# A change to a kernel

A Trainium2 kernel in raw Bass. Each change is traced through the code before it is run; then its result is given, and at the end why.

## The inputs

From the reference program:

~~~python
kernel_name = 'mk_audio_tower_d2_tok_audfeat768_r4_840298'
~~~

The reference program's inputs, by name, type and shape:

~~~text
x: float32 [64, 90, 375]
L0_tok_W: float32 [192, 1440]
L0_tok_b: float32 [192]
L0_attn_W_qkv: float32 [192, 576]
L0_attn_b_qkv: float32 [576]
L0_attn_W_out: float32 [192, 192]
L0_attn_b_out: float32 [192]
L0_ffn_gate_w: float32 [8, 192]
L0_ffn_w13: float32 [8, 1024, 192]
L0_ffn_w2: float32 [8, 192, 512]
L0_ffn_norm_w: float32 [8, 192]
L1_attn_norm_w: float32 [4, 192]
L1_attn_norm_b: float32 [4, 192]
L1_attn_in_proj_w: float32 [4, 768, 192]
L1_attn_conv_w: float32 [4, 384, 4]
L1_attn_conv_b: float32 [4, 384]
L1_attn_x_proj_w: float32 [4, 44, 384]
L1_attn_dt_proj_w: float32 [4, 384, 12]
L1_attn_dt_proj_b: float32 [4, 384]
L1_attn_A_log: float32 [4, 384, 16]
L1_attn_D_skip: float32 [4, 384]
L1_attn_out_proj_w: float32 [4, 192, 384]
L1_attn_norm_f_w: float32 [192]
L1_attn_norm_f_b: float32 [192]
L1_ffn_Wg: float32 [8, 192]
L1_ffn_bg: float32 [8]
L1_ffn_W1: float32 [8, 192, 768]
L1_ffn_b1: float32 [8, 768]
L1_ffn_W2: float32 [8, 768, 192]
L1_ffn_b2: float32 [8, 192]
~~~

## The kernel

This version passes the check below. Parts that the changes do not touch are left out, as marked.

~~~python
from contextlib import ExitStack
import numpy as np
import concourse.bass as bass
from concourse import mybir
ALU = mybir.AluOpType
ACT = mybir.ActivationFunctionType
AX = mybir.AxisListType
F32 = mybir.dt.float32
BF16 = mybir.dt.bfloat16
U32 = mybir.dt.uint32
SEQS, CHANNELS, SAMPLES, PATCH = 64, 90, 375, 16
T = SAMPLES // PATCH
N = SEQS * T
CHANNEL_ROWS = -(-CHANNELS // 32) * 32
D = 192
DH = D // 2
CB = 16
CT = CB * T
NC = N // CT
GB = 4
# ... lines 21 to 26 stand in the diff
H0 = 512
H1 = 768
CAP = -(-5 * 2 * N // (4 * E))
LAYERS, DI, DS, DCONV, DTR = 4, 384, 16, 4, 12
DT3 = DI // 128
TAPS = DCONV - 1
SP = CAP // 4
TS = 128
NT = (2 * N + E * (TS - 1)) // TS
# ... lines 36 to 53 left out
class Norm:
    def __init__(self, nc, sb, sem, name, consts, mean_bank, var_bank, rep_bank):
        self.nc, self.consts = nc, consts
# ... lines 57 to 59 left out
        self.inv = sb(name + "_inv", [GT, GC])
# ... lines 61 to 63 left out
        self.summed = sem(name + "_summed")
# ... lines 65 to 68 left out
        self.scaled = sem(name + "_scaled")
# ... lines 70 to 73 left out
    def pe_square(self, pe, n, sq):
# ... lines 75 to 79 left out
        mm.then_inc(self.summed, 1)
# ... lines 81 to 90 left out
    def act_square(self, act, n, sq, xc):
        act.wait_ge(self.centred, n + 1)
        act.activation(sq, xc, ACT.Square).then_inc(self.squared, 1)
    def dve_eps(self, dve, n):
        dve.wait_ge(self.summed, n + 1)
        dve.tensor_scalar(self.ve[:], self.var_bank[0:GT, 0:GC], 1.0, LN_EPS,
                          ALU.mult, ALU.add).then_inc(self.eps_added, 1)
# ... lines 98 to 100 left out
    def dve_invert(self, dve, n):
        dve.wait_ge(self.rooted, n + 1)
        dve.reciprocal(self.inv[:], self.std[:]).then_inc(self.inverted, 1)
# ... lines 104 to 109 left out
def whole_norm(sb, sem, name, banks, consts, src, xc, sq, dst):
    ve = sb(name + "_var_eps", [GT, NG])
    std = sb(name + "_std", [GT, NG])
    inv = sb(name + "_inv", [GT, NG])
    meaned, centred, squared = sem(name + "_meaned"), sem(name + "_centred"), sem(name + "_squared")
    summed, eps_added, rooted = sem(name + "_summed"), sem(name + "_eps_added"), sem(name + "_rooted")
    inverted, spread, scaled = sem(name + "_inverted"), sem(name + "_spread"), sem(name + "_scaled")
# ... lines 117 to 153 left out
def embed(nc, banks, stream, x, tok_w, tok_b, consts, const_srcs, cleared):
    with ExitStack() as ctx:
        sb = lambda name, shape, dt=F32: ctx.enter_context(nc.sbuf_tensor(name, shape, dt))
        sem = ctx.enter_context(Semaphores(nc))
# ... lines 158 to 174 left out
        summed = [sem(f"patch_half{k}_summed") for k in range(2)]
# ... lines 176 to 198 left out
        def _(dve):
            for c in range(NC):
# ... lines 201 to 206 left out
                for q in range(K):
                    for p in range(q * WP, (q + 1) * WP):
                        last = dve.tensor_copy(patches[c % 2][0:CHANNELS, p], signal[:, p])
# ... lines 210 to 234 left out
        def _(act):
            act.wait_ge(b_landed, 16)
            for c in range(NC):
                for k in range(2):
                    act.wait_ge(summed[k], c + 1)
                    act.activation(stream[:, k, c * CT:(c + 1) * CT], banks[k][0:DH, 0:CT], ACT.Identity,
                                   bias=b[:, k:k + 1]).then_inc(stored[k], 1)
def attention(nc, banks, stream, consts, qk_w, qk_b, v_w, v_b, out_w, out_b, rope):
    with ExitStack() as ctx:
        sb = lambda name, shape, dt=F32: ctx.enter_context(nc.sbuf_tensor(name, shape, dt))
        sem = ctx.enter_context(Semaphores(nc))
# ... lines 246 to 253 left out
        sq = sb("at_sq", [DH, 2, N])
        xn = sb("at_xn", [DH, 2, N])
# ... lines 256 to 264 left out
        ex = sb("exps", [GT, 2, 4, GT])
# ... lines 266 to 270 left out
        on_pe, on_dve, on_act, scaled = whole_norm(sb, sem, "at", banks, consts, stream, xc, sq, xn)
# ... lines 272 to 276 left out
        turned = sem("qk_rotated")
# ... lines 278 to 401 left out
        def store_context(act, c, g):
            act.wait_ge(ctx_turned, GC * c + g + 1)
            act.activation(cx[:, :, g * GT:(g + 1) * GT], banks[7][0:DH, 0:2 * GT].rearrange("p (k t) -> p k t", k=2),
                           ACT.Copy).then_inc(ctx_stored, 1)
        @block.scalar
        def _(act):
            on_act(act)
            act.wait_ge(landed, 16 * 7)
            act.wait_ge(scaled, NC)
            with act.Fori(0, NC) as c:
                act.wait_ge(v_summed, GC * c + 1)
                act.activation(xl[:], chunk(xn, c), ACT.Copy).then_inc(copied, 1)
                for j in range(J):
                    act.wait_ge(projected, J * c + j + 1)
                    if j >= 2:
                        act.wait_ge(turned, J * c + j - 1)
                        act.wait_ge(cos_done, J * c + j - 1)
                    act.activation(biased_t[:, j % 2], banks[j % 2][:, 0:CT], ACT.Identity, bias=bqk[:, j:j + 1]).then_inc(biased, 1)
                for u in range(U + 4):
                    if u < U:
# ... lines 422 to 424 left out
                        act.activation(ex[:, u % 2], sx[:, u % 2], ACT.Exp).then_inc(exped, 1)
                    if 1 <= u <= U:
# ... lines 427 to 430 left out
                        act.activation(pt[:, v % 2].rearrange("p a b -> p (a b)"), banks[2 + v % 2][0:GT, 0:4 * GT], ACT.Copy).then_inc(exps_stored, 1)
# ... lines 432 to 434 left out
        def _(dve):
# ... lines 436 to 439 left out
            with dve.Fori(0, NC) as c:
                dve.wait_ge(mixed, U * c + 1)
                for j in range(J):
                    b = j % 2
                    dve.wait_ge(turned, J * c + j + 1)
                    dve.tensor_tensor(t2[:, b], banks[2 + b][:, 0:CT], cos_sin[:, 1], ALU.mult).then_inc(sin_done, 1)
                    dve.wait_ge(sin_done, J * c + j + 1)
                    dve.wait_ge(cos_done, J * c + j + 1)
                    if j < QT:
                        for i in range(4):
                            q = slice(32 * i, 32 * i + 32)
                            last = dve.tensor_tensor(qm[q, 4 * j + i], t1[q, b], t2[q, b], ALU.add)
                    else:
                        last = dve.tensor_tensor(kt[:, j - QT], t1[:, b], t2[:, b], ALU.add)
                    last.then_inc(roped, 1)
                for g in range(GC):
                    dve.wait_ge(v_summed, GC * c + g + 2)
                    dve.tensor_tensor(va[:, g, :, 0:HD], banks[4 + g][0:GT, 0:D].rearrange("p (h d) -> p h d", h=HEADS),
                                      bv[:].rearrange("p (h d) -> p h d", h=HEADS), ALU.add).then_inc(v_stored, 1)
                def norm_context(g):
                    dve.wait_ge(mixed, U * c + QT * (g + 1) + 1)
                    heads = banks[6][0:GT, 0:HEADS * (HD + 1)].rearrange("p (h d) -> p h d", h=HEADS)
                    dve.reciprocal(rec[:].unsqueeze(2), heads[:, :, HD:HD + 1]).then_inc(inverted, 1)
                    dve.wait_ge(inverted, GC * c + g + 1)
                    if g >= 1:
                        dve.wait_ge(ctx_turned, GC * c + g)
                    dve.tensor_tensor(cn[:], heads[:, :, 0:HD], rec[:].unsqueeze(2).broadcast_to([GT, HEADS, HD]),
                                      ALU.mult).then_inc(normed, 1)
                for u in range(U):
# ... lines 469 to 472 left out
                    dve.scalar_tensor_tensor(sm[:, b], banks[b][0:GT, 0:4 * GT].rearrange("p (i t) -> p i t", i=4), HD ** -0.5,
                                             consts["mask"][:].unsqueeze(1).broadcast_to([GT, 4, GT]),
                                             ALU.mult, ALU.add).then_inc(masked, 1)
                    dve.wait_ge(masked, U * c + u + 1)
                    dve.tensor_reduce(mx[:, b], sm[:, b], AX.X, ALU.max).then_inc(maxed, 1)
                    if u >= 5 and (u - 5) % QT == 0:
                        norm_context((u - 5) // QT)
                for g in range((U - 1 - 5) // QT + 1, GC):
                    norm_context(g)
                for m in range(2):
# ... lines 483 to 529 stand in the diff
        chosen_ready = sem("chosen_ready")
# ... lines 531 to 536 stand in the diff
        eps_added = sem("row_eps_added")
        rooted = sem("rows_rooted")
        scaled = sem("rows_scaled")
# ... lines 540 to 546 stand in the diff
            sp.dma_start(gw[:], gate_w).then_inc(landed, 16)
            if gate_b is not None:
                sp.dma_start(gb[:], gate_b).then_inc(landed, 16)
        all_landed = 16 if gate_b is None else 32
# ... lines 551 to 589 stand in the diff
        def _(dve):
            steps = [0]
            def then(instruction):
# ... lines 593 to 640 stand in the diff
                while shift < E:
                    dve.tensor_copy(upto[1 - u][:, 0:shift], upto[u][:, 0:shift])
                    then(dve.tensor_tensor(upto[1 - u][:, shift:E], upto[u][:, shift:E], upto[u][:, 0:E - shift], ALU.add))
                    shift, u = 2 * shift, 1 - u
                dve.tensor_tensor(past_e[:], upto[u][0:1].unsqueeze(1).broadcast_to([1, NT, E]),
                                  consts["counting"][0:1].unsqueeze(2).broadcast_to([1, NT, E]), ALU.is_le)
                then(dve.tensor_tensor(need[:], upto[u][:], need[:], ALU.subtract))
                dve.tensor_reduce(tile_f[:], past_e[:], AX.X, ALU.add)
                then(dve.tensor_scalar(base[:], need[:], float(TS), None, ALU.mult))
# ... lines 650 to 656 stand in the diff
                    dve.tensor_tensor(picked[1][k][:], kept[:], is_k[k][:], ALU.mult)
                last = dve.tensor_tensor(picked[2][k][:], sel[:], is_k[k][:], ALU.mult)
            then(last)
            for k in range(2):
                dve.tensor_reduce(slot_k[:, :, k], picked[0][k][:], AX.X, ALU.add)
                if gated:
                    dve.tensor_reduce(kept_k[:, :, k], picked[1][k][:], AX.X, ALU.add)
                last = dve.tensor_reduce(exp_k[:, :, k], picked[2][k][:], AX.X, ALU.add)
            then(last)
            if gated:
                then(dve.tensor_tensor(past[:], slot_k[:], consts["own_rows"][:], ALU.subtract))
                then(dve.tensor_tensor(past[:], past[:], kept_k[:], ALU.mult))
                dve.tensor_tensor(target_f[:], past[:], consts["own_rows"][:], ALU.add)
                then(dve.tensor_tensor(source_f[:], slot_k[:], kept_k[:], ALU.mult))
                then(dve.tensor_copy(target[:], target_f[:]))
                dve.tensor_copy(r["source"][:], source_f[:])
                then(dve.tensor_tensor(exp_k[:], exp_k[:], kept_k[:], ALU.mult))
# ... lines 674 to 680 stand in the diff
                then(dve.tensor_reduce(ms[:], sq[:], AX.X, ALU.add))
                dve.tensor_scalar(ms[:], ms[:], 4.0 / D, RMS_EPS, ALU.mult, ALU.add).then_inc(eps_added, 1)
# ... lines 683 to 705 stand in the diff
    with ExitStack() as ctx:
        sb = lambda name, shape, dt=F32: ctx.enter_context(nc.sbuf_tensor(f"moe0_{name}", shape, dt))
        sem = ctx.enter_context(Semaphores(nc, "moe0_"))
        wi = [sb(f"expert_in{u}", [DH, 2, 2 * H0]) for u in range(2)]
        wo = [sb(f"expert_out{u}", [128, tiles, D]) for u in range(2)]
        nw = sb("expert_norms", [DH, E, 2])
        rows = [sb(f"slot_rows{u}", [SP, CG, D]) for u in range(2)]
# ... lines 713 to 719 left out
        turned, inputs_ready = sem("slots_turned"), sem("slot_inputs_ready")
# ... lines 721 to 723 left out
        written = [sem(f"results{u}_written") for u in range(2)]
# ... lines 725 to 729 left out
        def _(sp):
            sp.dma_start(nw[:], norm_w).then_inc(norms_landed, 16)
            for e in range(E):
# ... lines 733 to 735 left out
                sp.dma_start(rows[u][:], rows_of(slots, e)).then_inc(rows_landed[u], 16)
# ... lines 737 to 739 left out
        def _(pe):
            def turn(e):
                pe.wait_ge(rows_landed[e % 2], 16 * (e // 2 + 1))
                for k in range(2):
# ... lines 744 to 748 left out
                    mm.then_inc(turned, 1)
# ... lines 750 to 837 left out
def tiled_experts(nc, banks, consts, slots, results, tiles_of, w, weights_landed):
    tiles = H1 // 128
    with ExitStack() as ctx:
        sb = lambda name, shape, dt=F32: ctx.enter_context(nc.sbuf_tensor(f"moe1_{name}", shape, dt))
        sem = ctx.enter_context(Semaphores(nc, "moe1_"))
# ... lines 843 to 846 left out
        rows, xt = two("slot_rows", [TS, D]), two("slot_inputs", [DH, 2, TS])
        hid, ys = two("tile_hidden", [128, tiles, TS]), two("tile_results", [TS, D])
        rows_landed = [sem(f"slot_rows{u}_landed") for u in range(2)]
        turned, inputs_ready = sem("slots_turned"), sem("slot_inputs_ready")
# ... lines 851 to 853 left out
        written = [sem(f"results{u}_written") for u in range(2)]
        block = ctx.enter_context(nc.Block())
        FIRST = 4
# ... lines 857 to 914 left out
        def _(act):
            def inputs(t, u):
                act.wait_ge(turned, t + 1)
                act.activation(xt[u][:].rearrange("p k t -> p (k t)"), banks[4 + u][0:DH, 0:2 * TS], ACT.Copy).then_inc(inputs_ready, 1)
            def body(t, u, half):
                for part, hs in enumerate((range(FIRST), range(FIRST, tiles))):
# ... lines 921 to 923 left out
                    for h in hs:
                        last = act.activation(hid[u][:, h], banks[2 * u + part][:, h % FIRST * TS:(h % FIRST + 1) * TS], ACT.Gelu, bias=bi[u][:, h:h + 1])
                    last.then_inc(hid_ready, 1)
# ... lines 927 to 931 left out
        def _(dve):
# ... lines 933 to 935 left out
            def stage_in(t, u, e):
# ... lines 937 to 940 left out
                dve.tensor_scalar(wi[u][:].unsqueeze(1), w["in"][:, bass.ds(e, 1)], 1.0, None, ALU.mult).then_inc(in_staged, 1)
            def stage_out(t, u, e):
                if not (known(t) and t < 2):
                    dve.wait_ge(second_summed, t)
                dve.tensor_scalar(wo[u][:].unsqueeze(1), w["out"][:, bass.ds(e, 1)], 1.0, None, ALU.mult).then_inc(out_staged, 1)
            def keep(t, u, half):
                e = expert_of(t)
                dve.wait_ge(second_summed, t + 2)
                if not (known(t) and t < 2):
                    dve.wait_ge(written[u], 16 * half)
                dve.tensor_tensor(ys[u][:].unsqueeze(1), banks[6 + u][:, 0:D].unsqueeze(1), w["b_out"][:, bass.ds(e, 1)], ALU.add).then_inc(results_stored, 1)
# ... lines 952 to 962 left out
            stage_out(0, 0, e)
            over_tiles(dve, body)
            keep(NT - 1, (NT - 1) % 2, (NT - 1) // 2)
def combine(nc, tag, banks, consts, stream, r, results, out=None):
# ... lines 967 to 974 stand in the diff
        written = sem("out_written")
# ... lines 976 to 996 stand in the diff
                        dve.wait_ge(step, steps)
                last.then_inc(combined, 1)
# ... lines 999 to 1024 stand in the diff
        sem = ctx.enter_context(Semaphores(nc))
        in_p = sb("layer_in", [DH, 2 * 2 * DI + 4])
        in_w = in_p[:, 0:4 * DI].rearrange("p (k e) -> p k e", k=2)
        norm_w, norm_b = in_p[:, 4 * DI:4 * DI + 2], in_p[:, 4 * DI + 2:4 * DI + 4]
# ... lines 1029 to 1039 left out
        sq = sb("ss_sq", [DH, 2, CT])
        xn = sb("ss_xn", [DH, 2, CT])
# ... lines 1042 to 1056 left out
        DEEP = 4
# ... lines 1058 to 1100 left out
        gated = sem("y_gated_ready")
# ... lines 1102 to 1136 left out
        def _(pe):
# ... lines 1138 to 1230 left out
            last = NC * LAYERS - 1
# ... lines 1232 to 1235 left out
        def _(act):
# ... lines 1237 to 1240 left out
            def affine(n, l):
# ... lines 1242 to 1244 left out
                for k in range(2):
                    last = act.activation(un[:, k], xn[:, k], ACT.Identity, bias=norm_b[:, k:k + 1], scale=norm_w[:, k:k + 1])
# ... lines 1247 to 1258 left out
            def first_tap(n, d):
# ... lines 1260 to 1262 left out
                act.activation(conv[:, d].rearrange("p (b t) -> p b t", t=T), padded[:, d, :, 0:T], ACT.Identity,
                               bias=conv_b[:, d:d + 1], scale=conv_w[:, d, 0:1]).then_inc(tap0, 1)
# ... lines 1265 to 1312 left out
            def states(n, l, c):
# ... lines 1314 to 1319 left out
                for s in range(DS):
# ... lines 1321 to 1324 left out
                    for d in range(DT3):
                        last = act.activation(da[:, s % DEEP, d, :, 1:], dt[:, c % 2, d].rearrange("p (b t) -> p b t", t=T)[:, :, 1:],
# ... lines 1327 to 1338 left out
        def _(dve):
# ... lines 1340 to 1351 left out
            def split_bc(n, c):
# ... lines 1353 to 1355 left out
                summed = banks[6][0:2 * DS, 0:CT]
# ... lines 1357 to 1403 left out
            def add_mixed(n, c):
                dve.wait_ge(out_summed, n + 2)
                for k in range(2):
                    last = dve.tensor_tensor(resid[:, k, c * CT:(c + 1) * CT], resid[:, k, c * CT:(c + 1) * CT],
                                             banks[6 + k][0:DH, 0:CT], ALU.add)
                last.then_inc(added, 1)
            def feed(n, c, s):
# ... lines 1411 to 1416 left out
                dve.tensor_tensor(dbx[:, s % DEEP].rearrange("p (d t) -> p d t", d=DT3), dtx[:, c % 2],
                                  banks[3 + s % 2][:, 0:CT].unsqueeze(1).broadcast_to([128, DT3, CT]), ALU.mult).then_inc(fed, 1)
            def states(n, l, c):
                for s in range(DS):
# ... lines 1421 to 1429 left out
                    dve.tensor_tensor_scan(hs[:, s % DEEP], da[:, s % DEEP].rearrange("p d b t -> p (d b t)"), dbx[:, s % DEEP], 0.0,
                                           ALU.mult, ALU.add).then_inc(scanned, 1)
# ... lines 1432 to 1442 left out
            last = NC * LAYERS - 1
# ... lines 1444 to 1446 left out
        def _(pool):
            def gate(n, c):
                pool.wait_ge(skipped, DT3 * (n + 1) + 1)
                pool.wait_ge(z_silued, n + 1)
                pool.tensor_tensor(yg[:], yg[:], zs[:, c % 2], ALU.mult).then_inc(gated, 1)
            def states(n, l, c):
                for s in range(DS):
# ... lines 1454 to 1458 left out
                    pool.tensor_tensor(prod[:, s % DEEP].rearrange("p (d t) -> p d t", d=DT3),
                                       hs[:, s % DEEP].rearrange("p (d t) -> p d t", d=DT3),
                                       cs[:, s % DEEP].unsqueeze(1).broadcast_to([128, DT3, CT]), ALU.mult).then_inc(produced, 1)
# ... lines 1462 to 1465 left out
def normalise_tokens(nc, tag, banks, consts, src, dst):
    with ExitStack() as ctx:
        sb = lambda name, shape, dt=F32: ctx.enter_context(nc.sbuf_tensor(f"{tag}_{name}", shape, dt))
        sem = ctx.enter_context(Semaphores(nc, tag + "_"))
        xc, sq = sb("nt_xc", [DH, 2, N]), sb("nt_sq", [DH, 2, N])
        on_pe, on_dve, on_act, _ = whole_norm(sb, sem, "nt", banks, consts, src, xc, sq, dst)
# ... lines 1472 to 1475 left out
def add_last_norm(nc, banks, consts, stream, resid, last_wb):
    with ExitStack() as ctx:
        sb = lambda name, shape, dt=F32: ctx.enter_context(nc.sbuf_tensor(name, shape, dt))
        sem = ctx.enter_context(Semaphores(nc))
        xc, sq, xn = sb("ln_xc", [DH, 2, N]), sb("ln_sq", [DH, 2, N]), sb("ln_xn", [DH, 2, N])
        wb = sb("ln_wb", [DH, 2, 2])
        wb_landed, affined = sem("last_wb_landed"), sem("last_affined")
        on_pe, on_dve, on_act, scaled = whole_norm(sb, sem, "ln", banks, consts, resid, xc, sq, xn)
# ... lines 1484 to 1490 left out
        def _(dve):
            on_dve(dve)
            dve.wait_ge(scaled, NC)
            dve.wait_ge(wb_landed, 16)
            for k in range(2):
                dve.tensor_scalar(xn[:, k], xn[:, k], wb[:, 0, k:k + 1], wb[:, 1, k:k + 1], ALU.mult, ALU.add).then_inc(affined, 1)
# ... lines 1497 to 1504 stand in the diff
    for h in range(4):
        for i in range(0, HD, 2):
            rotate[32 * h + i + 1, 32 * h + i] = -1.0
            rotate[32 * h + i, 32 * h + i + 1] = 1.0
    seq = np.arange(GT) // T
    freq = (1.0 / 10000.0 ** (np.arange(0, HD, 2, dtype=f) / f(HD))).astype(f)
    angle = np.arange(T, dtype=f)[:, None] * freq[None]
    angle = np.concatenate([angle, angle], -1).T
    rope = np.zeros((128, 2, CB, T), f)
    for h in range(4):
        rope[32 * h:32 * h + HD, 0] = np.cos(angle)[:, None]
        rope[32 * h:32 * h + HD, 1] = np.sin(angle)[:, None]
# ... lines 1517 to 1525 stand in the diff
        sb = lambda name, shape, dt=F32: ctx.enter_context(nc.sbuf_tensor(name, shape, dt))
        psum = ctx.enter_context(nc.psum_tensor("banks", [128, 8, 512], F32))
        banks = [psum[:, b] for b in range(8)]
        stream = sb("stream", [DH, 2, N])
        consts = {name: sb("const_" + name, shape, dt) for name, (shape, dt) in CONSTS.items()}
# ... lines 1531 to 1544 left out
            return show(stream[:])
        attention(nc, banks, stream, consts, a["qk_w"], a["qk_b"], a["v_w"], a["v_b"], a["attn_out_w"], a["attn_out_b"], a["rope"])
        if probe == "attn":
            return show(stream[:])
        with ExitStack() as inner:
# ... lines 1550 to 1556 stand in the diff
            combine(nc, "combine0", banks, consts, stream, r, results0)
        if probe == "moe0":
            return show(stream[:])
        with ExitStack() as inner:
            resid = inner.enter_context(nc.sbuf_tensor("resid", [DH, 2, N], F32))
# ... lines 1562 to 1566 left out
        with ExitStack() as inner:
            isb = lambda name, shape, dt=F32: inner.enter_context(nc.sbuf_tensor("moe1_" + name, shape, dt))
            xn = isb("x", [DH, 2, N])
# ... lines 1570 to 1573 left out
            weights_landed = inner.enter_context(nc.semaphore("moe1_weights_landed"))
            load_experts(nc, w, weights_landed, a["moe1_in"], a["moe1_b_in"], a["moe1_out"], a["moe1_b_out"])
            normalise_tokens(nc, "norm1", banks, consts, stream, xn)
            route(nc, "route1", banks, consts, stream, xn, a["gate1_w"], a["gate1_b"], r, slots1, tiles_of, None)
# ... lines 1578 to 1585 stand in the diff
    return w.reshape(n, 128, *w.shape[1:]).swapaxes(0, 1)
def laid_out(i):
    a, a["rope"] = constants()
    a["x"] = i["x"]
# ... lines 1590 to 1610 left out
    flat = lambda w: tiles(w, DT3).reshape(128, -1)
    a["ss_conv"] = np.stack([np.concatenate([flat(m["conv_w"][l]), flat(m["conv_b"][l]), flat(m["dt_proj_b"][l]), flat(x_w[l].T)], 1)
                             for l in range(LAYERS)])
    a["ss_dt_w"] = m["dt_proj_w"].transpose(0, 2, 1)
    a["ss_out"] = np.stack([np.concatenate([flat(m["D_skip"][l]), flat(m["out_proj_w"][l].T)], 1) for l in range(LAYERS)])
# ... lines 1616 to 1622 stand in the diff
    a["moe1_b_out"] = np.tile(i["L1_ffn_b2"], (TS, 1, 1))
    return {name: np.ascontiguousarray(v) for name, v in a.items()}
def kernel(**inputs):
    import concourse.bacc as bacc
# ... lines 1627 to 1634 left out
~~~

## The check

Each version is built for the chip and then run in the instruction-level simulator with its race detector on. The run must end, and the outputs must be finite and agree with the reference within bounds. A version can fail by a data race, a semaphore race, a deadlock, NaN or inf, wrong values, a read of memory that it has not written, or a refusal by the build. The simulator fills memory that was never written with NaN and refuses most reads of bytes that still belong to an earlier tile. The race detector takes semaphore waits and drains, with what follows from them, as order. Queue order serves between TensorE's matmuls and transposes, except in the row-tile case below; on another engine it does not order a compute instruction's write after an earlier compute instruction's read, whatever the distance. It also counts as data races, when nothing orders them, two engines on one PSUM bank and 32-partition quadrant, reads included; two matmuls from different row tiles of one tiling mode into one bank and quadrant; and two Pool instructions in which different Q7 cores both read or both write the same 16 partitions, the cores being counted from each operand's start partition. A wait on an engine's compute instruction covers its earlier compute instructions. Most reads of SBUF or PSUM bytes last written under another tensor's name are refused, padding included.

## Change 1, to the kernel above

~~~diff
--- before.py
+++ after.py
@@ -21,6 +21,9 @@
 GT = GB * T
 NG = N // GT
 GC = CT // GT
+RT = 128
+RG = -(-N // RT)
+RQ = 3
 HEADS, HD = 12, 16
 QT = 3
 E = 8
@@ -483,47 +486,51 @@
                     dve.wait_ge(out_summed, 2 * c + m + 1)
                     half = stream[:, m, bass.ds(c * CT, CT)]
                     dve.scalar_tensor_tensor(half, banks[4 + m][0:DH, 0:CT], bo[:, m:m + 1], half, ALU.add, ALU.add).then_inc(added, 1)
+def tokens(g):
+    return slice(g * RT, min(N, (g + 1) * RT))
+def size(g):
+    return tokens(g).stop - tokens(g).start
 def route(nc, tag, banks, consts, stream, xn, gate_w, gate_b, r, slots, tiles_of, capacity):
     with ExitStack() as ctx:
         sb = lambda name, shape, dt=F32: ctx.enter_context(nc.sbuf_tensor(f"{tag}_{name}", shape, dt))
         sem = ctx.enter_context(Semaphores(nc, tag + "_"))
         gw = sb("gate_w", [DH, 2, E])
-        gb = sb("gate_b", [GT, E])
-        lg = sb("logits", [GT, NG, E])
-        top = sb("top_values", [GT, NG, 8])
-        ti = sb("top_indices", [GT, NG, 8], U32)
-        tf = sb("top_indices_f", [GT, NG, 2])
-        is_k = [sb(f"is_expert{k}", [GT, NG, E]) for k in range(2)]
-        chosen = sb("chosen", [GT, NG, E])
-        less = sb("logits_less_max", [GT, NG, E])
-        ex = sb("logit_exps", [GT, NG, E])
-        sel = sb("chosen_exps", [GT, NG, E])
-        total = sb("exp_total", [GT, NG])
-        inv = sb("exp_total_inverse", [GT, NG])
-        pre = [sb(f"group_prefix{u}", [GT, NG, E]) for u in range(2)]
-        place = sb("place_in_expert", [GT, NG, E])
-        slot = sb("slot_in_expert", [GT, NG, E])
-        kept = sb("kept", [GT, NG, E])
-        picked = [[sb(f"{what}_of_expert{k}", [GT, NG, E]) for k in range(2)] for what in ("slot", "kept", "exp")]
-        slot_k = sb("slot_k", [GT, NG, 2])
-        kept_k = sb("kept_k", [GT, NG, 2])
-        exp_k = sb("exp_k", [GT, NG, 2])
-        past = sb("slot_less_own_row", [GT, NG, 2])
-        target_f = sb("target_f", [GT, NG, 2])
-        source_f = sb("source_f", [GT, NG, 2])
-        target = sb("scatter_rows", [GT, NG, 2], U32)
+        gb = sb("gate_b", [RT, E])
+        lg = sb("logits", [RT, RG, E])
+        top = sb("top_values", [RT, RG, 8])
+        ti = sb("top_indices", [RT, RG, 8], U32)
+        tf = sb("top_indices_f", [RT, RG, 2])
+        is_k = [sb(f"is_expert{k}", [RT, RG, E]) for k in range(2)]
+        chosen = sb("chosen", [RT, RG, E])
+        less = sb("logits_less_max", [RT, RG, E])
+        ex = sb("logit_exps", [RT, RG, E])
+        sel = sb("chosen_exps", [RT, RG, E])
+        total = sb("exp_total", [RT, RG])
+        inv = sb("exp_total_inverse", [RT, RG])
+        pre = [sb(f"group_prefix{u}", [RT, RG, E]) for u in range(2)]
+        place = sb("place_in_expert", [RT, RG, E])
+        slot = sb("slot_in_expert", [RT, RG, E])
+        kept = sb("kept", [RT, RG, E])
+        picked = [[sb(f"{what}_of_expert{k}", [RT, RG, E]) for k in range(2)] for what in ("slot", "kept", "exp")]
+        slot_k = sb("slot_k", [RT, RG, 2])
+        kept_k = sb("kept_k", [RT, RG, 2])
+        exp_k = sb("exp_k", [RT, RG, 2])
+        past = sb("slot_less_own_row", [RT, RG, 2])
+        target_f = sb("target_f", [RT, RG, 2])
+        source_f = sb("source_f", [RT, RG, 2])
+        target = sb("scatter_rows", [RT, RG, 2], U32)
         if capacity is None:
-            more = sb("tile_begun", [GT, E, NT])
-            need = sb("tiles_needed", [GT, E])
-            upto = [sb(f"tiles_upto{u}", [GT, E]) for u in range(2)]
-            base = sb("expert_base", [GT, E])
+            more = sb("tile_begun", [RT, E, NT])
+            need = sb("tiles_needed", [RT, E])
+            upto = [sb(f"tiles_upto{u}", [RT, E]) for u in range(2)]
+            base = sb("expert_base", [RT, E])
             past_e = sb("tile_past_expert", [1, NT, E])
             tile_f = sb("tile_expert_f", [1, NT])
         else:
-            sq = sb("row_squares", [GT, NG, D])
-            ms = sb("row_square_sum", [GT, NG])
-            root = sb("row_root", [GT, NG])
-            rinv = sb("row_root_inverse", [GT, NG])
+            sq = sb("row_squares", [RT, RG, D])
+            ms = sb("row_square_sum", [RT, RG])
+            root = sb("row_root", [RT, RG])
+            rinv = sb("row_root_inverse", [RT, RG])
         landed = sem("gate_landed")
         logits_summed = sem("logits_summed")
         step = sem("routing_step")
@@ -531,6 +538,7 @@
         counted = sem("chosen_counted")
         less_ready = sem("logits_less_max_ready")
         exped = sem("logits_exped")
+        pad_zeroed = sem("row_padding_zeroed")
         row_turned = sem("row_turned")
         row_stored = sem("row_stored")
         squared = sem("rows_squared")
@@ -540,7 +548,7 @@
         targets_ready = sem("targets_ready")
         scattered = sem("rows_scattered")
         block = ctx.enter_context(nc.Block())
-        last_of = lambda tile, k: tile[:, :, k:k + 1].broadcast_to([GT, NG, E])
+        last_of = lambda tile, k: tile[:, :, k:k + 1].broadcast_to([RT, RG, E])
         gated = capacity is not None
         @block.sync
         def _(sp):
@@ -551,39 +559,41 @@
         @block.tensor
         def _(pe):
             pe.wait_ge(landed, all_landed)
-            for g in range(NG):
+            for g in range(RG):
                 for k in range(2):
-                    mm = pe.matmul(banks[0][0:GT, g * E:(g + 1) * E], xn[:, k, g * GT:(g + 1) * GT], gw[:, k], start=(k == 0), stop=(k == 1))
+                    mm = pe.matmul(banks[0][0:size(g), g * E:(g + 1) * E], xn[:, k, tokens(g)], gw[:, k], start=(k == 0), stop=(k == 1))
             mm.then_inc(logits_summed, 1)
             def turn(n):
-                g = n % NG
+                g = n % RG
                 if n >= 4:
                     pe.wait_ge(row_stored, n - 3)
                 for k in range(2):
-                    mm = pe.transpose(banks[4 + n % 4][0:GT, k * DH:(k + 1) * DH], (xn if n < NG else stream)[:, k, g * GT:(g + 1) * GT],
+                    mm = pe.transpose(banks[4 + n % 4][0:size(g), k * DH:(k + 1) * DH], (xn if n < RG else stream)[:, k, tokens(g)],
                                       consts["ident"][0:DH, 0:DH])
                 mm.then_inc(row_turned, 1)
-            for n in range(NG):
+            for n in range(RG):
                 turn(n)
             pe.wait_ge(chosen_ready, 1)
             flat = chosen[:].rearrange("p g e -> p (g e)")
-            pe.matmul(banks[1][0:GT, 0:NG * E], consts["before"][:], flat, start=True, stop=True)
-            pe.matmul(banks[2][0:GT, 0:NG * E], consts["ones"][0:GT, 0:GT], flat, start=True, stop=True).then_inc(counted, 1)
-            for n in range(NG, 2 * NG):
+            pe.matmul(banks[1][0:RT, 0:RG * E], consts["before"][:], flat, start=True, stop=True)
+            pe.matmul(banks[2][0:RT, 0:RG * E], consts["ones"][0:RT, 0:RT], flat, start=True, stop=True).then_inc(counted, 1)
+            for n in range(RG, 2 * RG):
                 turn(n)
         @block.scalar
         def _(act):
-            for n in range(2 * NG):
+            for n in range(2 * RG):
                 act.wait_ge(row_turned, n + 1)
-                rows = r["x_rows"] if n < NG else r["stream_rows"]
-                act.activation(rows[:, n % NG], banks[4 + n % 4][0:GT, 0:D], ACT.Copy).then_inc(row_stored, 1)
+                rows = r["x_rows"] if n < RG else r["stream_rows"]
+                m = size(n % RG)
+                act.activation(rows[0:m, n % RG], banks[4 + n % 4][0:m, 0:D], ACT.Copy).then_inc(row_stored, 1)
                 if n == 7:
                     act.wait_ge(less_ready, 1)
                     act.activation(ex[:], less[:], ACT.Exp).then_inc(exped, 1)
-                if n == NG - 1 and gated:
-                    act.wait_ge(row_stored, NG)
+                if n == RG - 1 and gated:
+                    act.wait_ge(row_stored, RG)
+                    act.wait_ge(pad_zeroed, 1)
                     act.activation(sq[:], r["x_rows"][:], ACT.Square).then_inc(squared, 1)
-                if n == NG + 3 and gated:
+                if n == RG + 3 and gated:
                     act.wait_ge(eps_added, 1)
                     act.activation(root[:], ms[:], ACT.Sqrt).then_inc(rooted, 1)
         @block.vector
@@ -593,48 +603,56 @@
                 steps[0] += 1
                 instruction.then_inc(step, 1)
                 dve.wait_ge(step, steps[0])
+            pad = slice(size(RG - 1), RT)
+            dve.memset(r["x_rows"][pad, RG - 1], 0.0).then_inc(pad_zeroed, 1)
+            then(dve.memset(lg[pad, RG - 1], 0.0))
             dve.wait_ge(landed, all_landed)
             dve.wait_ge(logits_summed, 1)
-            summed = banks[0][0:GT, 0:NG * E].rearrange("p (g e) -> p g e", e=E)
-            if gate_b is None:
-                then(dve.tensor_copy(lg[:], summed))
-            else:
-                then(dve.tensor_tensor(lg[:], summed, gb[:].unsqueeze(1).broadcast_to([GT, NG, E]), ALU.add))
-            for g in range(NG):
+            for rows, gs in ((slice(0, RT), slice(0, RG - 1)), (slice(0, size(RG - 1)), slice(RG - 1, RG))):
+                summed = banks[0][rows, gs.start * E:gs.stop * E].rearrange("p (g e) -> p g e", e=E)
+                if gate_b is None:
+                    last = dve.tensor_copy(lg[rows, gs], summed)
+                else:
+                    bias = gb[rows].unsqueeze(1).broadcast_to([rows.stop, gs.stop - gs.start, E])
+                    last = dve.tensor_tensor(lg[rows, gs], summed, bias, ALU.add)
+            then(last)
+            for g in range(RG):
                 last = dve.max(top[:, g], lg[:, g])
             then(last)
             dve.tensor_tensor(less[:], lg[:], last_of(top, 0), ALU.subtract).then_inc(less_ready, 1)
-            for g in range(NG):
+            for g in range(RG):
                 last = dve.max_index(ti[:, g], top[:, g], lg[:, g])
             then(last)
             then(dve.tensor_copy(tf[:], ti[:, :, 0:2]))
-            names = consts["counting"][:, 0:E].unsqueeze(1).broadcast_to([GT, NG, E])
+            names = consts["counting"][:, 0:E].unsqueeze(1).broadcast_to([RT, RG, E])
             dve.tensor_tensor(is_k[0][:], names, last_of(tf, 0), ALU.is_equal)
             then(dve.tensor_tensor(is_k[1][:], names, last_of(tf, 1), ALU.is_equal))
-            dve.tensor_tensor(chosen[:], is_k[0][:], is_k[1][:], ALU.add).then_inc(chosen_ready, 1)
+            then(dve.tensor_tensor(chosen[:], is_k[0][:], is_k[1][:], ALU.add))
+            dve.memset(chosen[pad, RG - 1], 0.0).then_inc(chosen_ready, 1)
             dve.wait_ge(chosen_ready, 1)
             dve.wait_ge(exped, 1)
             then(dve.tensor_tensor(sel[:], ex[:], chosen[:], ALU.mult))
             then(dve.tensor_reduce(total[:], (sel if gated else ex)[:], AX.X, ALU.add))
+            then(dve.memset(total[pad, RG - 1:RG], 1.0))
             then(dve.reciprocal(inv[:], total[:]))
             dve.wait_ge(counted, 1)
-            totals = banks[2][0:GT, 0:NG * E].rearrange("p (g e) -> p g e", e=E)
+            totals = banks[2][0:RT, 0:RG * E].rearrange("p (g e) -> p g e", e=E)
             dve.memset(pre[0][:, 0:1], 0.0)
-            then(dve.tensor_copy(pre[0][:, 1:NG], totals[:, 0:NG - 1]))
+            then(dve.tensor_copy(pre[0][:, 1:RG], totals[:, 0:RG - 1]))
             shift, u = 1, 0
-            while shift < NG:
+            while shift < RG:
                 dve.tensor_copy(pre[1 - u][:, 0:shift], pre[u][:, 0:shift])
-                then(dve.tensor_tensor(pre[1 - u][:, shift:NG], pre[u][:, shift:NG], pre[u][:, 0:NG - shift], ALU.add))
+                then(dve.tensor_tensor(pre[1 - u][:, shift:RG], pre[u][:, shift:RG], pre[u][:, 0:RG - shift], ALU.add))
                 shift, u = 2 * shift, 1 - u
-            within = banks[1][0:GT, 0:NG * E].rearrange("p (g e) -> p g e", e=E)
+            within = banks[1][0:RT, 0:RG * E].rearrange("p (g e) -> p g e", e=E)
             then(dve.tensor_tensor(place[:], pre[u][:], within, ALU.add))
             if gated:
                 then(dve.tensor_scalar(kept[:], place[:], float(capacity), None, ALU.is_lt))
                 starts = consts["expert_starts"][:].unsqueeze(1)
             else:
-                then(dve.tensor_tensor(base[:].unsqueeze(1), pre[u][:, NG - 1:NG], totals[:, NG - 1:NG], ALU.add))
-                then(dve.tensor_tensor(more[:], base[:].unsqueeze(2).broadcast_to([GT, E, NT]),
-                                       consts["tile_starts"][:].unsqueeze(1).broadcast_to([GT, E, NT]), ALU.is_gt))
+                then(dve.tensor_tensor(base[:].unsqueeze(1), pre[u][:, RG - 1:RG], totals[:, RG - 1:RG], ALU.add))
+                then(dve.tensor_tensor(more[:], base[:].unsqueeze(2).broadcast_to([RT, E, NT]),
+                                       consts["tile_starts"][:].unsqueeze(1).broadcast_to([RT, E, NT]), ALU.is_gt))
                 then(dve.tensor_reduce(need[:], more[:], AX.X, ALU.add))
                 then(dve.tensor_copy(upto[0][:], need[:]))
                 shift, u = 1, 0
@@ -650,7 +668,7 @@
                 then(dve.tensor_scalar(tile_f[:], tile_f[:], float(E - 1), None, ALU.min))
                 dve.tensor_copy(tiles_of[:], tile_f[:])
                 starts = base[:].unsqueeze(1)
-            then(dve.tensor_tensor(slot[:], place[:], starts.broadcast_to([GT, NG, E]), ALU.add))
+            then(dve.tensor_tensor(slot[:], place[:], starts.broadcast_to([RT, RG, E]), ALU.add))
             for k in range(2):
                 dve.tensor_tensor(picked[0][k][:], slot[:], is_k[k][:], ALU.mult)
                 if gated:
@@ -674,7 +692,7 @@
             else:
                 dve.tensor_copy(r["source"][:], slot_k[:])
                 then(dve.tensor_copy(target[:], slot_k[:]))
-            then(dve.tensor_tensor(r["weights"][:], exp_k[:], inv[:].unsqueeze(2).broadcast_to([GT, NG, 2]), ALU.mult))
+            then(dve.tensor_tensor(r["weights"][:], exp_k[:], inv[:].unsqueeze(2).broadcast_to([RT, RG, 2]), ALU.mult))
             if gated:
                 then(dve.tensor_tensor(r["weight_sum"][:].unsqueeze(2), r["weights"][:, :, 0:1], r["weights"][:, :, 1:2], ALU.add))
                 dve.wait_ge(squared, 1)
@@ -683,23 +701,23 @@
                 dve.wait_ge(rooted, 1)
                 then(dve.reciprocal(rinv[:], root[:]))
                 then(dve.tensor_scalar(rinv[:], rinv[:], 2.0, None, ALU.mult))
-                for q in range(NC):
-                    gs = slice(q * GC, (q + 1) * GC)
-                    last = dve.tensor_tensor(sq[:, gs], r["x_rows"][:, gs], rinv[:, gs].unsqueeze(2).broadcast_to([GT, GC, D]), ALU.mult)
+                for q in range(RG // RQ):
+                    gs = slice(q * RQ, (q + 1) * RQ)
+                    last = dve.tensor_tensor(sq[:, gs], r["x_rows"][:, gs], rinv[:, gs].unsqueeze(2).broadcast_to([RT, RQ, D]), ALU.mult)
                     last.then_inc(scaled, 1)
             dve.wait_ge(step, steps[0])
             dve.sem_inc(targets_ready, 1)
         @block.gpsimd
         def _(pool):
             pool.wait_ge(targets_ready, 1)
-            pool.wait_ge(row_stored, NG)
-            for g in range(NG):
-                if gated and g % GC == 0:
-                    pool.wait_ge(scaled, g // GC + 1)
+            pool.wait_ge(row_stored, RG)
+            for g in range(RG):
+                if gated and g % RQ == 0:
+                    pool.wait_ge(scaled, g // RQ + 1)
                 for k in range(2):
-                    pool.indirect_dma_start(slots, bass.IndirectOffsetOnAxis(target[:, g, k:k + 1], 0),
-                                            (sq if gated else r["x_rows"])[:, g], None).then_inc(scattered, 16)
-            pool.wait_ge(scattered, 16 * 2 * NG)
+                    pool.indirect_dma_start(slots, bass.IndirectOffsetOnAxis(target[0:size(g), g, k:k + 1], 0),
+                                            (sq if gated else r["x_rows"])[0:size(g), g], None).then_inc(scattered, 16)
+            pool.wait_ge(scattered, 16 * 2 * RG)
 def gated_experts(nc, banks, consts, slots, results, w_in, w_out, norm_w):
     CG = CAP // SP
     tiles = H0 // 128
@@ -967,8 +985,8 @@
     with ExitStack() as ctx:
         sb = lambda name, shape, dt=F32: ctx.enter_context(nc.sbuf_tensor(f"{tag}_{name}", shape, dt))
         sem = ctx.enter_context(Semaphores(nc, tag + "_"))
-        got = sb("gathered", [GT, NG, 2, D])
-        gathered = [[sem(f"gathered{k}_{g}") for k in range(2)] for g in range(NG)]
+        got = sb("gathered", [RT, RG, 2, D])
+        gathered = [[sem(f"gathered{k}_{g}") for k in range(2)] for g in range(RG)]
         step = sem("combine_step")
         combined = sem("rows_combined")
         turned = sem("combined_turned")
@@ -976,21 +994,22 @@
         block = ctx.enter_context(nc.Block())
         @block.gpsimd
         def _(pool):
-            for g in range(NG):
+            for g in range(RG):
                 for k in range(2):
-                    pool.indirect_dma_start(got[:, g, k], None, results, bass.IndirectOffsetOnAxis(r["source"][:, g, k:k + 1], 0)).then_inc(gathered[g][k], 16)
+                    pool.indirect_dma_start(got[0:size(g), g, k], None, results, bass.IndirectOffsetOnAxis(r["source"][0:size(g), g, k:k + 1], 0)).then_inc(gathered[g][k], 16)
         @block.vector
         def _(dve):
             steps = 0
-            for g in range(NG):
-                rows = r["stream_rows"][:, g]
+            for g in range(RG):
+                m = size(g)
+                rows = r["stream_rows"][0:m, g]
                 if "weight_sum" in r:
-                    dve.scalar_tensor_tensor(rows, r["x_rows"][:, g], r["weight_sum"][:, g:g + 1], rows, ALU.mult, ALU.add).then_inc(step, 1)
+                    dve.scalar_tensor_tensor(rows, r["x_rows"][0:m, g], r["weight_sum"][0:m, g:g + 1], rows, ALU.mult, ALU.add).then_inc(step, 1)
                     steps += 1
                     dve.wait_ge(step, steps)
                 for k in range(2):
                     dve.wait_ge(gathered[g][k], 16)
-                    last = dve.scalar_tensor_tensor(rows, got[:, g, k], r["weights"][:, g, k:k + 1], rows, ALU.mult, ALU.add)
+                    last = dve.scalar_tensor_tensor(rows, got[0:m, g, k], r["weights"][0:m, g, k:k + 1], rows, ALU.mult, ALU.add)
                     if k == 0:
                         last.then_inc(step, 1)
                         steps += 1
@@ -999,26 +1018,31 @@
         if out is None:
             @block.tensor
             def _(pe):
-                for g in range(NG):
+                for g in range(RG):
                     pe.wait_ge(combined, g + 1)
                     for k in range(2):
-                        mm = pe.transpose(banks[g // GC + 4 * k][0:DH, (g % GC) * GT:(g % GC + 1) * GT],
-                                          r["stream_rows"][:, g, k * DH:(k + 1) * DH], consts["ident"][0:GT, 0:GT])
+                        m = size(g)
+                        mm = pe.transpose(banks[g // RQ + 4 * k][0:DH, (g % RQ) * RT:(g % RQ) * RT + m],
+                                          r["stream_rows"][0:m, g, k * DH:(k + 1) * DH], consts["ident"][0:m, 0:m])
                     mm.then_inc(turned, 1)
             @block.scalar
             def _(act):
-                for c in range(NC):
-                    act.wait_ge(turned, GC * (c + 1))
+                for q in range(RG // RQ):
+                    act.wait_ge(turned, RQ * (q + 1))
+                    first, last = q * RQ * RT, min(N, (q + 1) * RQ * RT)
                     for k in range(2):
-                        act.activation(stream[:, k, c * CT:(c + 1) * CT], banks[c + 4 * k][0:DH, 0:CT], ACT.Copy)
+                        act.activation(stream[:, k, first:last], banks[q + 4 * k][0:DH, 0:last - first], ACT.Copy)
         else:
             @block.sync
             def _(sp):
-                for q in range(NC):
-                    sp.wait_ge(combined, GC * (q + 1))
-                    sp.dma_start(out.rearrange("b t d -> (b t) d").rearrange("(g p) d -> p g d", p=GT)[:, q * GC:(q + 1) * GC],
-                                 r["stream_rows"][:, q * GC:(q + 1) * GC]).then_inc(written, 16)
-                sp.wait_ge(written, 16 * NC)
+                flat = out.rearrange("b t d -> (b t) d")
+                for q in range(RG // RQ):
+                    sp.wait_ge(combined, RQ * (q + 1))
+                    whole = range(q * RQ, min(RG - 1, (q + 1) * RQ))
+                    sp.dma_start(flat[whole.start * RT:whole.stop * RT].rearrange("(g p) d -> p g d", p=RT),
+                                 r["stream_rows"][:, whole.start:whole.stop]).then_inc(written, 16)
+                sp.dma_start(flat[tokens(RG - 1)], r["stream_rows"][0:size(RG - 1), RG - 1]).then_inc(written, 16)
+                sp.wait_ge(written, 16 * (RG // RQ + 1))
 def state_space(nc, banks, consts, resid, params_in, params_conv, dt_w, params_out, a_log):
     with ExitStack() as ctx:
         sb = lambda name, shape, dt=F32: ctx.enter_context(nc.sbuf_tensor(name, shape, dt))
@@ -1497,8 +1521,8 @@
                 dve.wait_ge(affined, k + 1)
                 dve.tensor_tensor(stream[:, k], stream[:, k], xn[:, k], ALU.add)
 CONSTS = {"mean": ([DH, DH], F32), "ident": ([128, 128], F32), "ones": ([128, 128], F32), "rotate": ([128, 128], F32),
-          "mask": ([GT, GT], F32), "before": ([GT, GT], F32), "counting": ([GT, NT], F32), "tile_starts": ([GT, NT], F32),
-          "expert_starts": ([GT, E], F32), "own_rows": ([GT, NG, 2], F32)}
+          "mask": ([GT, GT], F32), "before": ([RT, RT], F32), "counting": ([RT, NT], F32), "tile_starts": ([RT, NT], F32),
+          "expert_starts": ([RT, E], F32), "own_rows": ([RT, RG, 2], F32)}
 def constants():
     f = np.float32
     rotate = np.zeros((128, 128), f)
@@ -1517,9 +1541,9 @@
     return {
         "mean": np.full((DH, DH), 1.0 / D, f), "ident": np.eye(128, dtype=f), "ones": np.ones((128, 128), f), "rotate": rotate,
         "mask": np.where(seq[:, None] == seq[None], 0.0, MASKED).astype(f),
-        "before": np.triu(np.ones((GT, GT), f), 1), "counting": np.tile(np.arange(NT, dtype=f), (GT, 1)),
-        "tile_starts": np.tile(np.arange(NT, dtype=f) * TS, (GT, 1)), "expert_starts": np.tile(np.arange(E, dtype=f) * CAP, (GT, 1)),
-        "own_rows": (E * CAP + np.arange(2 * N, dtype=f)).reshape(NG, GT, 2).swapaxes(0, 1),
+        "before": np.triu(np.ones((RT, RT), f), 1), "counting": np.tile(np.arange(NT, dtype=f), (RT, 1)),
+        "tile_starts": np.tile(np.arange(NT, dtype=f) * TS, (RT, 1)), "expert_starts": np.tile(np.arange(E, dtype=f) * CAP, (RT, 1)),
+        "own_rows": (E * CAP + np.arange(2 * RG * RT, dtype=f)).reshape(RG, RT, 2).swapaxes(0, 1),
         "part_rows": np.tile(np.eye(2 * DS, dtype=f), (3, 1))}, rope.reshape(128, 2, CT)
 def audio_tower(nc, a, out, probe=None):
     with ExitStack() as ctx:
@@ -1550,7 +1574,7 @@
             isb = lambda name, shape, dt=F32: inner.enter_context(nc.sbuf_tensor("moe0_" + name, shape, dt))
             xf = isb("x", [DH, 2, N])
             r = routed_rows(isb)
-            r["weight_sum"] = isb("weight_sum", [GT, NG])
+            r["weight_sum"] = isb("weight_sum", [RT, RG])
             normalise_tokens(nc, "norm0", banks, consts, stream, xf)
             route(nc, "route0", banks, consts, stream, xf, a["gate0_w"], None, r, slots0, None, CAP)
             gated_experts(nc, banks, consts, slots0, results0, a["moe0_in"], a["moe0_out"], a["moe0_norm"])
@@ -1578,8 +1602,8 @@
             tiled_experts(nc, banks, consts, slots1, results1, tiles_of, w, weights_landed)
             combine(nc, "combine1", banks, consts, stream, r, results1, out)
 def routed_rows(sb):
-    return {"x_rows": sb("x_rows", [GT, NG, D]), "stream_rows": sb("stream_rows", [GT, NG, D]),
-            "weights": sb("pair_weights", [GT, NG, 2]), "source": sb("gather_rows", [GT, NG, 2], U32)}
+    return {"x_rows": sb("x_rows", [RT, RG, D]), "stream_rows": sb("stream_rows", [RT, RG, D]),
+            "weights": sb("pair_weights", [RT, RG, 2]), "source": sb("gather_rows", [RT, RG, 2], U32)}
 def halves(w):
     return w.reshape(2, DH, *w.shape[1:]).swapaxes(0, 1)
 def tiles(w, n):
@@ -1616,7 +1640,7 @@
     a["ss_a_log"] = np.stack([flat(w) for w in m["A_log"]], 1)
     a["last_wb"] = np.stack([halves(m["norm_f_w"]), halves(m["norm_f_b"])], 1)
     a["gate1_w"] = halves(i["L1_ffn_Wg"].T)
-    a["gate1_b"] = np.tile(i["L1_ffn_bg"], (GT, 1))
+    a["gate1_b"] = np.tile(i["L1_ffn_bg"], (RT, 1))
     a["moe1_in"] = np.stack([halves(w) for w in i["L1_ffn_W1"]], 1)
     a["moe1_out"] = np.stack([tiles(w, H1 // 128) for w in i["L1_ffn_W2"]], 1)
     a["moe1_b_in"] = np.stack([tiles(b, H1 // 128) for b in i["L1_ffn_b1"]], 1)
~~~

### Trace

1. Hunks in order.
   - Constants `RT`, `RG`, `RQ`.
   - Helpers `tokens`, `size`; route tensors go from [GT, NG, ..] to [RT, RG, ..].
   - New semaphore `pad_zeroed`; `last_of` shape.
   - Route PE: logits in bank 0, turns in banks 4 to 7, counts in banks 1 and 2.
   - Route ACT: row copies, Exp at n 7, Square at `RG - 1`, Sqrt at `RG + 3`.
   - Route DVE: memsets of `x_rows`, `lg`, `chosen`, `total`; split logit copy; prefix; scaling by `RQ`.
   - Pool scatter with `size(g)` rows.
   - `combine`: gathers, DVE rows, transposes to banks `g // RQ + 4 * k`, ACT copy to `stream`, output DMAs.
   - Constants, `weight_sum`, `routed_rows`, `gate1_b`.

2. Numbers. T = 375 // 16 = 23, N = 1472, CT = 368, NC = 4, GT = 92, NG = 16. RG = 12; groups 0 to 10 hold 128 tokens and group 11 holds 1408 to 1472, 64 tokens. `RG // RQ` = 4 exactly. `pad` = 64:128. Free sizes fall from 16 to 12 groups, so the space per partition shrinks and no sum is needed.

3. Logits. For g = 0 the output is banks[0][0:128, 0:8], for g = 5 columns 40:48, for g = 11 [0:64, 88:96]. Each group closes its two matmuls before the next `start`, so clearing the bank's bits harms no open sum (the Trainium skill, PSUM page, says bits are cleared and data kept). Does DVE read bank 0 rows 64:128 of columns 88:96, never written here? The pair loop reads [0:128, 0:88] and [0:64, 88:96]. It does not. The bias is `gb[0:128]` over 11 groups, then `gb[0:64]` over one; `gate1_b` is tiled to RT rows.

4. `lg[pad, 11]` is zeroed by a memset inside `then`, so its step wait precedes `max`. The copies write other partitions or columns of `lg`, and `then(last)` covers both of them. All 128 rows of `lg` are initialised when `max` reads.

5. Pad rows through the top-2. `lg` is 0, top 0, `less` 0, exp 1. Could ties in `max_index` yield an odd index? Whatever index results, `is_k` is 0 or 1 by comparison, and `chosen[pad, 11]` is set to zero after `then` of the add. PE waits `chosen_ready` 1, posted by that memset, which stands behind the completed add. Counts in banks 1 and 2 therefore exclude pad tokens. Both matmuls have K = 128, M = 128, 96 columns; `before` is [128,128] and `ones` is big enough.

6. Does a zero denominator make inf? `sel` pad = 1 * 0 = 0, so the gated `total` is 0 there. `then(dve.memset(total[pad, RG - 1:RG], 1.0))` stands between the waited reduce and the reciprocal. Closed. In the ungated route `total` would be 8 and also becomes 1. `exp_k` in the pad is 0, weights 0.

7. Prefix: pre[0][:, 0:1] zero, 1:12 from totals 0:11. Shifts 1, 2, 4, 8 take `u` 0,1,0,1,0, ending in pre[0]. At shift 8, 8:12 adds 0:4. Each write of the other buffer follows a `then` wait. The token order g * 128 + p is the natural order, so places and capacity cuts agree with the 92-wide form.

8. `x_rows` squares. ACT reads all 128 rows of `x_rows`. Rows 64:128 of group 11 come from the first DVE memset, with `pad_zeroed`; ACT waits 1 on it and 12 on `row_stored`. Is there a cycle? The memset precedes every DVE wait. ACT's own copy writes [0:64, 11], disjoint. The zero rows give ms = `RMS_EPS`, a finite root and reciprocal.

9. The route's order of waits. ACT at n = 7 posts row_stored 8, then waits `less_ready`, which needs only logits. PE turn 11 needs row_stored 8: available. PE then waits `chosen_ready`, which needs no ACT work; turn 12 needs row_stored 9, reached once Exp is done. ACT at n = 11 posts `squared`. At n = 15 it needs row_turned 16; turn 15 needs row_stored 12, already posted. DVE waits `counted`, `squared`, then posts `eps_added`, and ACT posts `rooted`. Turn 23 needs row_stored 20. No cycle.

10. Banks 4 to 7: turn n reuses the bank of n - 4 after row_stored n - 3, the completion of that copy. For n = 11 the transpose writes 64 rows and ACT reads `banks[7][0:64, 0:192]`. DVE touches only banks 0, 1, 2, after `logits_summed` and `counted`; PE writes to them only before those. No bank is shared at once.

11. Scaling and scatter. q = 0..3 covers groups 0:3 to 9:12; Pool waits scaled 1, 2, 3, 4 at g = 0, 3, 6, 9. Offsets are `target[0:size(g), ..]`, so pad tokens scatter nothing. `own_rows` for the last real pair is E * CAP + 2943, the same as before; the larger entries belong to pads alone. Total 16 * 24 = 384 is met by 24 DMAs. The allocation of `slots` is left out, but its real index range did not grow.

12. Combine rows: gathers write `got[0:m]`, DVE reads exactly 0:m of `got`, `stream_rows`, `weights`. Per g, the step wait orders the in-place additions, and each `gathered[g][k]` serves a single DMA. ACT wrote `stream_rows[0:64, 11]` in the route; the upper half is never read.

13. Combine PE: g = 0 writes banks 0 and 4, columns 0:128; g = 5 banks 1 and 5, 256:384; g = 11 banks 3 and 7, 256:320 with a 64 by 64 identity. Does the K = 64 transpose clash with the K = 128 ones in bank 3? All begin at partition 0, so none is in another row tile of one mode. The Trainium skill's TensorE page says matmuls complete in program order. ACT reads q = 0 columns 0:384 after turned 3, and q = 3 takes stream 1152:1472 from 0:320 after turned 12. PE by then writes only other banks.

14. Output: q = 0, 1, 2 send three groups, q = 3 sends groups 9 and 10 after combined 12. The tail DMA sends tokens 1408:1472 from rows 0:64 of group 11, also behind combined 12. Five DMAs make 80, matching 16 * (4 + 1). All 1472 rows are covered once.

15. Weighing. The new partition starts are 0 and 64 only, and all two-input DVE operands of the changed code start at 0. `CONSTS` shapes match `constants()` for every altered name. The riskiest new access is the Square over padding of `x_rows`, closed by `act.wait_ge(pad_zeroed, 1)`; next is the reciprocal of padded totals, closed by the memset to 1.0. No fault was found, so a pass is forecast.

Verdict before the run: it passes the check (chance of passing: 90 in 100).

### Result

The version passed the check.

## Why change 1 passed

A near version produced NaN or inf:

~~~text
NonfiniteError: route0_exp_total_inverse has 128 nonfinite elements, 4.166666666666666%
~~~

From that version to this one:

~~~diff
--- before.py
+++ after.py
@@ -634,4 +634,5 @@
             then(dve.tensor_tensor(sel[:], ex[:], chosen[:], ALU.mult))
             then(dve.tensor_reduce(total[:], (sel if gated else ex)[:], AX.X, ALU.add))
+            then(dve.memset(total[pad, RG - 1:RG], 1.0))
             then(dve.reciprocal(inv[:], total[:]))
             dve.wait_ge(counted, 1)
~~~

The easiest place to break was the softmax denominator of the padding tokens. N is 1472 and `RG` is 12, so group 11 has 64 real tokens and `pad` is rows 64:128. `dve.memset(chosen[pad, RG - 1], 0.0)` keeps padding out of the counts, but it also makes `sel` zero there. In the gated route `total` sums `sel`, so those 64 entries are exactly 0. `then(dve.memset(total[pad, RG - 1:RG], 1.0))` replaces them with 1.0. The step waits put it after the reduce and before `then(dve.reciprocal(inv[:], total[:]))`.

The near version differs only by that memset. Its message names `route0_exp_total_inverse`, which is `inv` of the gated route. The share, 4.1666 %, equals 64 of the 1536 elements of [128, 12], the padding entries of group 11. The message's count of 128 is twice 64; the share and the name fit.

The rule, that a non-finite value can fail the check even on the way, comes from the check and the message. Padding is never scattered, and the combine reads only `0:m` rows.

On a chip. No chip run of this version is shown, and a pass in the simulator leaves that open.

The trace in hindsight. The forecast was right. Step 6 decided it: the gated `total` is 0 in the padding, and the memset to 1.0 stands between the waited reduce and the reciprocal. The near version's run confirms that risk. Step 2 is too broad: the group-sized tensors shrink, but `before` goes from [GT, GT] to [RT, RT], 92 to 128 columns, or 144 bytes more per partition, while `own_rows` gives back only 32. Where the route's tensors are not allocated, as in `attention`, the space therefore grows slightly, and the pass shows that it fits. Recounted: 1472 tokens with 64 in group 11, 24 scatters making 384, five output DMAs making 80, and the last real pair at E * CAP + 2943. Step 8's doubt, the Square over padded `x_rows`, and step 9's doubt about a cycle are settled for the checker by the pass. Step 11 rested in part on the left-out allocation of `slots`.

To carry over. When tiles are widened so that the last group has padding rows, follow a padding row through masks, sums and reciprocals: a mask that zeroes it for counting can make a later denominator 0, and a check that watches intermediates fails even if no output reads the row.
